# A change to a kernel

A Trainium2 kernel in raw Bass. Each change is traced through the code before it is run; then its result is given, and at the end why.

## The inputs

The reference program's inputs, by name, type and shape:

~~~text
x: float32 [100000, 64]
src: int32 [50000]
dst: int32 [50000]
edge_type_8: int32 [50000]
node_type_4: int32 [100000]
L0_gnn_k_lin: float32 [4, 64, 64]
L0_gnn_q_lin: float32 [4, 64, 64]
L0_gnn_v_lin: float32 [4, 64, 64]
L0_gnn_a_lin: float32 [4, 64, 64]
L0_gnn_rel_att: float32 [8, 64, 64]
L0_gnn_rel_msg: float32 [8, 64, 64]
L0_gnn_rel_pri: float32 [8]
L0_gnn_skip: float32 [4]
L1_gnn_proj_cosim: float32 [64, 64]
L1_gnn_W_ffn: float32 [64, 64]
L1_gnn_b_ffn: float32 [64]
L2_gnn_W0: float32 [64, 128]
L2_gnn_b0: float32 [128]
L2_gnn_W1: float32 [128, 64]
L2_gnn_b1: float32 [64]
L3_gnn_Wq: float32 [64, 64]
L3_gnn_bq: float32 [64]
L3_gnn_Wk: float32 [64, 64]
L3_gnn_bk: float32 [64]
L3_gnn_Wv: float32 [64, 64]
L3_gnn_bv: float32 [64]
L3_gnn_Wo: float32 [64, 64]
L3_gnn_bo: float32 [64]
L3_gnn_Wf: float32 [64, 64]
L3_gnn_bf: float32 [64]
L3_gnn_gamma: float32 [64]
L3_gnn_beta: float32 [64]
~~~

## The kernel

This version passes the check below. Parts that the changes do not touch are left out, as marked.

~~~python
from contextlib import ExitStack
import numpy as np
import concourse.bass as bass
from concourse import mybir
P = 128
D = 64
NODES = 100000
EDGES = 50000
GE = 512
TU = GE // P
U = 3
NG = -(-EDGES // (GE * U)) * U
EP = NG * GE
CH = EP // P
GN = 1024
RN = GN // P
NP = NG * GN
PADN = NODES
TW = 68
FAR = 8388608.0
BIG = 1.7e38
# ... lines 22 to 27 stand in the diff
ACT = mybir.ActivationFunctionType
AX = mybir.AxisListType.X
CONST_COLS = [("ident", 128), ("ones", 128), ("heads", 128), ("types", 4), ("rels", 4), ("less_rels", 4), ("eps", 1)]
# ... lines 31 to 46 left out
class Step:
    def __init__(self, n, k, s, u):
        self.n, self.k, self.s, self.u = n, k, s, u
    def back(self, lag):
        return Step(self.n - lag, self.k + (self.s - lag) // self.u, (self.s - lag) % self.u, self.u)
    def on(self):
        return not isinstance(self.n, int) or 0 <= self.n < NG
    def first(self):
# ... lines 55 to 58 left out
def wait(eng, sem, value, passed=None):
    if isinstance(value, int) and value <= 0:
        return
    eng.wait_ge(sem, value)
    if passed is not None and not isinstance(value, int):
        eng.sem_inc(passed, 1)
class Chain:
    def __init__(self, eng, sem, step, per):
        self.eng, self.sem, self.base, self.per, self.i = eng, sem, step.n * per, per, 0
# ... lines 68 to 72 left out
    def put(self, ins):
        self.i += 1
        assert self.i <= self.per
        ins.then_inc(self.sem, 1)
# ... lines 77 to 80 left out
class Norm:
    def __init__(self, sb, sem, name, rows):
        self.rows = rows
        self.sum = sb(f"{name}_sum", [P, rows], F32)
        self.cent = sb(f"{name}_cent", [P, rows, D], F32)
        self.sq = sb(f"{name}_sq", [P, rows, D], F32)
        self.ss = sb(f"{name}_ss", [P, rows], F32)
        self.std = sb(f"{name}_std", [P, rows], F32)
        self.rstd = sb(f"{name}_rstd", [P, rows], F32)
        self.centered = sem(f"{name}_centered")
        self.squared = sem(f"{name}_squared")
        self.summed = sem(f"{name}_summed")
        self.rooted = sem(f"{name}_rooted")
        self.chain = sem(f"{name}_chain")
    def over(self, small):
        return small[:, :].unsqueeze(2).broadcast_to([P, self.rows, D])
    def total(self, v, x):
        return v.tensor_reduce(self.sum[:, :], x, AX, ALU.add)
    def shift(self, v, x):
        v.scalar_tensor_tensor(out=self.cent[:, :, :], in0=self.over(self.sum), scalar=-1.0 / D, in1=x,
                               op0=ALU.mult, op1=ALU.add).then_inc(self.centered, 1)
# ... lines 102 to 104 left out
    def square(self, a, st):
        a.wait_ge(self.centered, st.n + 1)
        wait(a, self.summed, st.n)
        a.activation(self.sq[:, :, :], self.cent[:, :, :], ACT.Square).then_inc(self.squared, 1)
    def sum_squares(self, a, st):
        a.wait_ge(self.centered, st.n + 1)
# ... lines 111 to 126 left out
class Scope:
    def __init__(self, nc, ctx, tag):
        self.nc, self.ctx, self.tag, self.used = nc, ctx, tag, []
        ctx.callback(self.clear)
# ... lines 131 to 134 left out
    def sb(self, name, shape, dt=F32):
        return self.ctx.enter_context(self.nc.sbuf_tensor(f"{self.tag}_{name}", shape, dt))
    def ps(self, name, shape, dt=F32):
        return self.ctx.enter_context(self.nc.psum_tensor(f"{self.tag}_ps_{name}", shape, dt))
    def sem(self, name):
        self.used.append(self.nc.alloc_semaphore(f"{self.tag}_s_{name}"))
        return self.used[-1]
# ... lines 142 to 153 left out
def build(nc, x, node_type, src_idx, dst_idx, etype_row, dst_row, chunk_id, edge_id, consts, weights, out):
# ... lines 155 to 163 left out
    e.SD = dram("sd", [EP, D])
# ... lines 165 to 171 left out
    e.logit = dram("logit", [EP])
    e.alpha = dram("alpha", [EP])
    e.first_edge = dram("first_edge", [EP])
    with ExitStack() as ctx:
        keep = Scope(nc, ctx, "keep")
        e.pe_passed, e.sp_passed, e.pool_passed = [keep.sem(f"{n}_passed") for n in ("pe", "sp", "pool")]
        e.cst = keep.sb("consts", [P, CONST_W])
        e.wts = keep.sb("weights", [P, WEIGHT_W])
        e.C = {n: e.cst[:, a:b] for n, (a, b) in CONST_AT.items()}
# ... lines 181 to 187 left out
        e.gather0 = keep.sb("gather0", [P, NG, 2 * TU], I32)
# ... lines 189 to 195 left out
        e.idxsd = keep.sb("idxsd", [P, CH], I32)
        e.idx2 = keep.sb("idx2", [P, CH], I32)
# ... lines 198 to 209 stand in the diff
    UT = 9
    NB = -(-CH // P)
    with ExitStack() as ctx:
# ... lines 213 to 226 left out
        dstf = s.sb("dstf", [P, NG, TU])
        types = s.sb("types", [P, NG * RN], I32)
        row = [s.sb(f"row{i}", [P, RN, TW]) for i in range(UT)]
        xin = [s.sb(f"x{i}", [P, RN, D]) for i in range(UT)]
        pt = s.ps("pt", [P, P])
        pc = s.ps("pc", [P, 1])
        ps_major = [s.ps(f"major{i}", [P, CH]) for i in range(3)]
# ... lines 234 to 239 left out
        with nc.Block() as block:
# ... lines 241 to 271 left out
            def _(act):
# ... lines 273 to 280 left out
                for i in range(UT):
                    act.wait_ge(row_out[i], 16 * (NG // UT))
# ... lines 283 to 347 left out
            def _(pe):
                wait(pe, loaded, 80, e.pe_passed)
                wait(pe, local_done, 1, e.pe_passed)
                pe.transpose(pt[0:1, :], start[:, CH - 1:CH], e.C["ident"]).then_inc(turned, 1)
                wait(pe, row_done, 1, e.pe_passed)
                pe.matmul(pc[:, :], rows[0:1, 0:P], e.C["ones"][0:1, 0:1], start=True, stop=True).then_inc(carried, 1)
# ... lines 354 to 359 left out
class Dense:
    PARTS = 4
    def __init__(self, s, e, first, count, tight=False):
        self.s, self.e, self.first, self.count, self.tight = s, e, first, count, tight
        slots = lambda name: [s.sb(f"d{name}_{i}", [P, RN, D]) for i in range(U)]
        one = lambda name: s.sb(f"d{name}", [P, RN, D])
        self.xin, self.x2b, self.h2, self.x3, self.h3, self.x4 = [slots(n) for n in ("x", "x2b", "h2", "x3", "h3", "x4")]
        self.x2, self.hx, self.f1 = one("x2"), one("hx"), one("f1")
        self.h2t, self.h3t = s.sb("dh2t", [P, GE]), s.sb("dh3t", [P, GE])
        self.hid = s.sb("dhid", [P, 2, GE])
        self.ps_t2 = s.ps("dt2", [P, GE])
        self.ps_t3 = self.ps_t2 if tight else s.ps("dt3", [P, GE])
        self.ps_hid = [s.ps("dhid0", [P, GE])]
        self.ps_hid.append(self.ps_hid[0] if tight else s.ps("dhid1", [P, GE]))
        self.ps_m, self.ps_h = s.ps("dm", [P, RN, D]), s.ps("dh", [P, RN, 2, D])
        self.n2, self.n3, self.n4 = s.norm("dn2", RN), s.norm("dn3", RN), s.norm("dn4", RN)
        self.x_in, self.h2_out, self.h3_out, self.x4_out = [s.sems(n) for n in ("dxi", "dh2o", "dh3o", "dx4o")]
        (self.x2_done, self.x2b_done, self.h2_done, self.x3_done, self.h3_done, self.hx_done, self.x4_done, self.f1_done,
         self.g1_done) = [s.sem(n) for n in ("dx2", "dx2b", "dh2", "dx3", "dh3", "dhx", "dx4", "df1", "dg1")]
        self.t2, self.t2_kept, self.hid_ready, self.hid_kept, self.m_ready = [
            s.sem(n) for n in ("dt2", "dt2k", "dhidr", "dhidk", "dmr")]
        self.t3, self.t3_kept, self.h_ready = [s.sem(n) for n in ("dt3", "dt3k", "dhr")]
        self.rows = lambda b: b.unsqueeze(1).broadcast_to([P, RN, D])
# ... lines 383 to 386 left out
    def steps(self):
        return self.count + 4
    def sync(self, sp, st):
        if self.on(st):
            wait(sp, self.x2b_done, st.n - (U - 1), self.e.sp_passed)
            sp.dma_start(self.xin[st.s][:, :, :], node_rows(self.e.x, self.at(st))).then_inc(self.x_in[st.s], 16)
        b = st.back(2)
        if self.on(b):
            wait(sp, self.h2_done, b.n + 1, self.e.sp_passed)
            sp.dma_start(node_rows(self.e.U2, self.at(b) + EP), self.h2[b.s][:, :, :]).then_inc(self.h2_out[b.s], 16)
        b = st.back(4)
        if self.on(b):
            wait(sp, self.h3_done, b.n + 1, self.e.sp_passed)
            sp.dma_start(node_rows(self.e.U3, self.at(b) + EP), self.h3[b.s][:, :, :]).then_inc(self.h3_out[b.s], 16)
        b = st.back(6)
        if self.on(b):
            wait(sp, self.x4_done, b.n + 1, self.e.sp_passed)
            sp.dma_start(node_rows(self.e.out, self.at(b)), self.x4[b.s][:, :, :]).then_inc(self.x4_out[b.s], 16)
    def sync_end(self, sp):
        for sems in (self.h2_out, self.h3_out, self.x4_out):
            for i in range(U):
                wait(sp, sems[i], 16 * len(range(i, self.count, U)), self.e.sp_passed)
    def vector(self, v, st, part):
        e, d, f, g = self.e, st, st.back(2), st.back(4)
        n2, n3, n4 = self.n2, self.n3, self.n4
        if part == 0:
# ... lines 413 to 419 left out
            if self.on(f):
                v.wait_ge(self.x3_done, f.n + 1)
                n3.total(v, self.x3[f.s][:, :, :]).then_inc(n3.chain, 1)
            if self.on(d):
                v.wait_ge(self.x_in[d.s], 16 * (d.k + 1))
                v.tensor_tensor(self.x2[:, :, :], self.xin[d.s][:, :, :], self.rows(e.relu_b[:, :]), ALU.add).then_inc(self.x2_done, 1)
        if part == 1:
# ... lines 427 to 436 left out
            if self.on(d):
                v.wait_ge(self.x2_done, d.n + 1)
                n2.total(v, self.x2[:, :, :]).then_inc(n2.chain, 1)
# ... lines 440 to 442 left out
        if part == 2:
            if self.on(f):
                n3.sumsq(v, f)
            if self.on(d):
                wait(v, self.x3_done, d.n - (U - 1))
                v.tensor_tensor(self.x2b[d.s][:, :, :], self.x2[:, :, :], self.rows(e.W["b1_row"]), ALU.add).then_inc(self.x2b_done, 1)
# ... lines 449 to 468 left out
    def scalar(self, a, st, part):
        e, d, f, g, d1, f1 = self.e, st, st.back(2), st.back(4), st.back(1), st.back(3)
        eps = e.C["eps"]
        def scale_rows(n, h, b, out, done):
            a.wait_ge(n.chain, 2 * b.n + 2)
            wait(a, out[b.s], 16 * b.k)
            for j in range(RN):
                m = a.activation(h[b.s][:, j, :], n.cent[:, j, :], ACT.Relu, scale=n.rstd[:, j:j + 1])
            m.then_inc(done, 1)
        if part == 0:
            if self.on(g):
                a.wait_ge(self.h_ready, g.n + 1)
                wait(a, self.n4.summed, g.n)
                a.activation(self.n4.sq[:, :, :], self.ps_h[:, :, 0, :], ACT.Square).then_inc(self.n4.squared, 1)
                self.n4.root(a, g, eps)
        if part == 1:
            if self.on(f):
                self.n3.square(a, f)
            if self.on(d1):
                a.wait_ge(self.t2, d1.n + 1)
                a.copy(self.h2t[:, :], self.ps_t2[:, :]).then_inc(self.t2_kept, 1)
            if self.on(f1):
                a.wait_ge(self.t3, f1.n + 1)
                a.copy(self.h3t[:, :], self.ps_t3[:, :]).then_inc(self.t3_kept, 1)
        if part == 2:
            if self.on(f):
                self.n3.root(a, f, eps)
            if self.on(d1):
                for half in range(2):
                    a.wait_ge(self.hid_ready, 2 * d1.n + half + 1)
                    a.activation(self.hid[:, half, :], self.ps_hid[half][:, :], ACT.Relu, bias=e.W["b0"]).then_inc(self.hid_kept, 1)
            if self.on(d):
                self.n2.square(a, d)
        if part == 3:
            if self.on(f):
                scale_rows(self.n3, self.h3, f, self.h3_out, self.h3_done)
            if self.on(d):
                self.n2.root(a, d, eps)
                scale_rows(self.n2, self.h2, d, self.h2_out, self.h2_done)
    def tensor(self, pe, st, part):
        e, d, f = self.e, st.back(1), st.back(3)
        passed = e.pe_passed
        def turn(ps, rows):
            for c in range(4):
                m = pe.transpose(ps[:, c * P:(c + 1) * P], rows[:, 2 * c:2 * c + 2, :].rearrange("p a f -> p (a f)"),
                                 e.C["ident"])
            return m
        if part == 0:
            if self.on(d):
                wait(pe, self.h2_done, d.n + 1, passed)
                wait(pe, self.t2_kept, d.n, passed)
# ... lines 520 to 532 stand in the diff
                    if self.tight:
                        wait(pe, self.hid_kept, 2 * d.n + half, passed)
                    else:
# ... lines 536 to 542 stand in the diff
                wait(pe, self.f1_done, f.n, passed)
                for bank in range(2):
                    pe.matmul(self.ps_h[:, 4 * bank:4 * bank + 4, :, :], e.C["ones"][0:1, :], self.e.bias_h[0:1, :, :, :],
# ... lines 546 to 550 left out
        if part == 3:
            if self.on(d):
# ... lines 553 to 556 left out
                    m = pe.matmul(self.ps_m[:, j, :], self.hid[:, a, c * P:(c + 1) * P], e.W["w1"],
                                  start=(j == 0), stop=(j == RN - 1), skip_group_check=True)
# ... lines 559 to 564 stand in the diff
        den = Dense(s, e, 0, count)
        ptr_out = s.sem("ptr_out")
        with nc.Block() as block:
            @block.gpsimd
            def _(pool):
                pairs = e.T0.rearrange("n (a b) -> (n a) b", b=2)
                for n in range(count):
                    wait(pool, den.x2_done, n, e.pool_passed)
                    for c in range(CH * n // count, CH * (n + 1) // count):
                        pool.indirect_dma_start(pairs, bass.IndirectOffsetOnAxis(ap=e.scat_ptr[:, c:c + 1], axis=0),
                                                e.ptr_pay[:, c, :], None, bounds_check=NP * TW // 2 - 1,
                                                oob_is_err=False).then_inc(ptr_out, 16)
                wait(pool, ptr_out, 16 * CH, e.pool_passed)
            @block.sync
            def _(sp):
                for n in range(count + 6):
                    den.sync(sp, den.step(n))
                den.sync_end(sp)
            @block.vector
            def _(v):
                for n in range(den.steps()):
                    for part in range(den.PARTS):
                        den.vector(v, den.step(n), part)
            @block.scalar
            def _(a):
                for n in range(den.steps()):
                    for part in range(den.PARTS):
                        den.scalar(a, den.step(n), part)
            @block.tensor
            def _(pe):
                for n in range(den.steps()):
                    for part in range(den.PARTS):
                        den.tensor(pe, den.step(n), part)
def scores(nc, e):
    with ExitStack() as ctx:
# ... lines 600 to 605 left out
        rest = s.sb("rest", [P, REST])
        rested = s.sem("rested")
# ... lines 608 to 612 left out
        prod = s.sb("prod", [D, GE])
        lmajor = s.sb("lmajor", [P, CH])
        lrows = s.sb("lrows", [P, NB, P])
        ps_t = s.ps("t", [P, 4, GE])
        ps_q, ps_kv, ps_r, ps_l = s.ps("q", [P, GE]), s.ps("kv", [P, GE]), s.ps("r", [D, GE]), s.ps("l", [P, TU])
        nrm = s.norm("n", R)
        gathered, et_in, h_out, xd_out, v_out = [s.sems(n) for n in ("g", "et", "ho", "xd", "vo")]
# ... lines 620 to 622 left out
        q_used, r_ready, kv_kept, prod_done, l_ready, l_kept = [s.sem(n) for n in ("qu", "rr", "kvk", "pd", "lr", "lk")]
        ptr_c = s.sem("ptr")
        with nc.Block() as block:
            @block.gpsimd
            def _(pool):
                def body(st):
# ... lines 629 to 633 left out
                    for u in range(R):
                        pool.indirect_dma_start(xg[i][:, u, :], None, e.T0,
                                                bass.IndirectOffsetOnAxis(ap=e.gather0[:, b.n, u:u + 1], axis=0),
                                                bounds_check=NP - 1, oob_is_err=False).then_inc(gathered[i], 16)
                        wait(pool, rested, b.n * R + u)
                        pool.memset(rest[:, :], 0.0).then_inc(rested, 1)
                run_groups(pool, body, U, 0)
            @block.sync
            def _(sp):
                def body(st):
                    if st.on():
                        wait(sp, q_used, st.n - (U - 1), e.sp_passed)
                        sp.dma_start(et[st.s][:, :], over_parts(e.etype_row, st.n * GE, P)).then_inc(et_in[st.s], 16)
                        wait(sp, gathered[st.s], 16 * R * (st.k + 1), e.sp_passed)
                        sp.dma_start(edge_rows(e.XD, st.n * GE, TW), xg[st.s][:, TU:R, :]).then_inc(xd_out[st.s], 16)
                    b = st.back(1)
                    if b.on():
                        wait(sp, h_done, b.n + 1, e.sp_passed)
                        sp.dma_start(edge_rows(e.U1, b.n * GE + EP), hid[b.s][:, 0:TU, :]).then_inc(h_out[b.s], 16)
# ... lines 653 to 662 left out
                for sems in (xd_out, h_out, v_out):
                    for i in range(U):
                        wait(sp, sems[i], 16 * (NG // U), e.sp_passed)
            @block.vector
            def _(v):
                def body(st):
# ... lines 669 to 673 left out
                    if st.on():
                        v.wait_ge(gathered[st.s], 16 * R * (st.k + 1))
# ... lines 676 to 688 left out
                    if g.on():
# ... lines 690 to 692 left out
                        v.tensor_tensor(prod[:, :], ps_r[:, :], kv[g.s][0:D, :], ALU.mult).then_inc(prod_done, 1)
# ... lines 694 to 785 left out
def softmax(nc, e):
    with ExitStack() as ctx:
# ... lines 788 to 796 left out
        ps_a, ps_b, ps_c = s.ps("a", [1, P]), s.ps("b", [1, P]), s.ps("c", [P, 1])
# ... lines 798 to 800 left out
        with nc.Block() as block:
# ... lines 802 to 827 left out
            def _(v):
# ... lines 829 to 833 left out
                def seg_scan(i, val, pre, x, is_max):
                    rev = slice(None, None, -1 if i % 2 else 1)
                    same = e.segn if i % 2 else e.segc
# ... lines 837 to 891 left out
def attend(nc, e):
    with ExitStack() as ctx:
# ... lines 894 to 897 left out
        same = [s.sb(f"same{i}", [D, GE]) for i in range(U)]
# ... lines 899 to 902 left out
        agg = [s.sb(f"agg{i}", [D, GE]) for i in range(U)]
# ... lines 904 to 909 left out
        ps_m, ps_y, ps_t = [s.ps(f"m{i}", [D, GE]) for i in range(U)], s.ps("y", [P, TU, 4, D]), s.ps("t", [P, GE])
        nrm = s.norm("n", TU)
        v_in, et_in, al_in, same_in, xd_in, h_out, xh_out = [s.sems(n) for n in ("v", "et", "al", "sa", "xd", "ho", "xho")]
        vx_low, vx_high, m_ready, am_done, agg_done, y_ready, y_sel, y2_done, y1_done, x1_done, h_done, turned, kept, oh_done, eq_off, eq_done = [
            s.sem(n) for n in ("vxl", "vxh", "mr", "am", "ag", "yr", "ys", "y2", "y1", "x1", "h", "tu", "kept", "oh", "eo", "ed")]
        with nc.Block() as block:
# ... lines 916 to 959 left out
            def _(v):
                def body(st):
# ... lines 962 to 990 left out
                    if b.on():
# ... lines 992 to 994 left out
                        wait(v, agg_done, b.n)
# ... lines 996 to 1003 left out
                    if b.on():
# ... lines 1005 to 1007 left out
                        v.tensor_tensor_scan(agg[i][:, :], same[i][:, :], am[:, :],
                                             0.0 if b.first() else agg[(i - 1) % U][:, GE - 1:GE],
                                             ALU.mult, ALU.add).then_inc(agg_done, 1)
                run_groups(v, body, U, 5)
            @block.scalar
            def _(a):
                def body(st):
                    g, t = st.back(5), st.back(6)
                    if t.on():
# ... lines 1017 to 1019 left out
                        a.copy(xh[t.s][:, :], ps_t[:, :]).then_inc(kept, 1)
# ... lines 1021 to 1027 left out
                    if st.on():
# ... lines 1029 to 1035 left out
                        a.activation(eq[i][:, :, :], eq[i][:, :, :], ACT.Relu, bias=e.C["ones"][:, 0:1], scale=-1.0).then_inc(eq_done, 1)
# ... lines 1037 to 1039 left out
                for sems in (h_out, xh_out):
                    for i in range(U):
                        a.wait_ge(sems[i], 16 * (NG // U))
            @block.tensor
            def _(pe):
                def body(st):
# ... lines 1046 to 1053 left out
                    if t.on():
                        wait(pe, h_done, t.n + 1, e.pe_passed)
                        wait(pe, kept, t.n, e.pe_passed)
                        for u in range(TU):
                            m = pe.transpose(ps_t[:, u * P:(u + 1) * P], hx[t.s][:, u, :], e.C["ident"])
                        m.then_inc(turned, 1)
                    if f.on():
                        wait(pe, agg_done, f.n + 1, e.pe_passed)
                        wait(pe, y_sel, f.n, e.pe_passed)
                        for u in range(TU):
                            m = pe.matmul(ps_y[:, u, :, :], agg[f.s][:, u * P:(u + 1) * P],
# ... lines 1065 to 1068 left out
def gather(pool, table, idx_all, gat, gathered, st, pos, rows, rest=None, rested=None):
    i = st.s
    for u in range(TU):
        c = pos * TU + u
        pool.indirect_dma_start(gat[i][:, u, :], None, table,
                                bass.IndirectOffsetOnAxis(ap=idx_all[:, c:c + 1], axis=0),
                                bounds_check=rows - 1, oob_is_err=False).then_inc(gathered[i], 16)
# ... lines 1076 to 1082 stand in the diff
        hd = [s.sb(f"hd{i}", [D, GE]) for i in range(U)]
        same = [s.sb(f"same{i}", [D, GE]) for i in range(U)]
        lastv = s.sb("lastv", [D, GE])
        hb = [s.sb(f"hb{i}", [D, GE]) for i in range(U)]
        prod = [s.sb(f"prod{i}", [D, GE]) for i in range(U)]
        diff = s.sb("diff", [D, GE])
# ... lines 1089 to 1091 left out
        sdr = [s.sb(f"sdr{i}", [P, TU, D]) for i in range(U)]
        nacc = s.sb("nacc", [P, 2, NG])
# ... lines 1094 to 1102 stand in the diff
        p_ready, relu_done, c_ready, c_kept, b_ready, b_kept, sq1, sq2 = [
            s.sem(n) for n in ("pr", "rd", "cr", "ck", "br", "bk", "sq1", "sq2")]
        cleared, fin, tot_done, n_ready, gate_done, rooted, clip_done = [
            s.sem(n) for n in ("clr", "fin", "td", "nr", "gd", "rt", "cl")]
        pos = lambda st: st.n * -1 + (NG - 1)
        with nc.Block() as block:
            @block.gpsimd
            def _(pool):
                def body(st):
                    wait(pool, turned, st.n - (U - 1), e.pool_passed)
                    wait(pool, sq1, st.n - (U - 1), e.pool_passed)
                    gather(pool, e.U1, e.idx1, hs, gathered, st, pos(st), 2 * EP)
                run_groups(pool, body, U, 0)
            @block.sync
            def _(sp):
                def body(st):
                    if st.on():
# ... lines 1120 to 1122 left out
                        sp.dma_start(same[i][:, :], over_parts(e.same_next, at, D)).then_inc(same_in[i], 16)
                    b = st.back(4)
# ... lines 1125 to 1131 stand in the diff
            def _(v):
                v.memset(nacc[D:P, :, :], 0.0).then_inc(cleared, 1)
                def body(st):
                    b = st.back(1)
# ... lines 1136 to 1142 stand in the diff
                        v.wait_ge(same_in[i], 16 * (st.k + 1))
                        v.scalar_tensor_tensor(out=lastv[:, :], in0=same[i][:, :], scalar=-1.0, in1=hd[i][:, :],
                                               op0=ALU.add, op1=ALU.mult).then_inc(last_done, 1)
                    if b.on():
                        v.wait_ge(diff_done, b.n + 1)
                        v.tensor_tensor_scan(sd[b.s][:, ::-1], same[b.s][:, ::-1], diff[:, ::-1],
                                             0.0 if b.first() else sd[(b.s - 1) % U][:, 0:1],
                                             ALU.mult, ALU.add).then_inc(sd_done, 1)
                    if st.on():
                        v.wait_ge(last_done, st.n + 1)
                        wait(v, sq2, st.n - (U - 1))
                        v.tensor_tensor_scan(hb[i][:, ::-1], same[i][:, ::-1], lastv[:, ::-1],
# ... lines 1155 to 1166 stand in the diff
                    ins.then_inc(fin, 1)
                    v.wait_ge(fin, n[0])
                v.wait_ge(sq1, NG)
                v.wait_ge(sq2, NG)
# ... lines 1171 to 1175 left out
                v.wait_ge(c_kept, NG)
# ... lines 1177 to 1181 left out
            def _(a):
                def body(st):
                    b = st.back(2)
                    if b.on():
                        a.wait_ge(p_ready, b.n + 1)
                        a.activation(act[:, :], ps_p[:, :], ACT.Relu).then_inc(relu_done, 1)
                    if st.on():
                        a.wait_ge(gathered[st.s], 16 * TU * (st.k + 1))
                        wait(a, sq1, st.n)
                        a.activation(junk_s[:, :, :], hs[st.s][:, :, :], ACT.Square,
                                     accum_out=nacc[:, 0, bass.ds(st.n, 1)]).then_inc(sq1, 1)
                    if b.on():
                        a.wait_ge(b_ready, b.n + 1)
                        wait(a, sd_out[b.s], 16 * b.k)
                        a.copy(sdr[b.s][:, :, :], ps_b[:, :, :]).then_inc(b_kept, 1)
                    if st.on():
                        a.wait_ge(hb_done, st.n + 1)
                        wait(a, sq2, st.n)
                        a.activation(junk_d[:, :], hb[st.s][:, :], ACT.Square,
                                     accum_out=nacc[0:D, 1, bass.ds(st.n, 1)]).then_inc(sq2, 1)
# ... lines 1202 to 1209 stand in the diff
                a.activation(e.gate[:, :], e.gate[:, :], ACT.Exp).then_inc(gate_done, 1)
            @block.tensor
            def _(pe):
                def body(st):
                    b = st.back(2)
                    if b.on():
                        wait(pe, prod_done, b.n + 1, e.pe_passed)
                        wait(pe, relu_done, b.n, e.pe_passed)
# ... lines 1218 to 1248 stand in the diff
        x1 = [s.sb(f"x1{i}", [D, GE]) for i in range(U)]
        agg = [s.sb(f"agg{i}", [D, GE]) for i in range(U)]
# ... lines 1251 to 1258 stand in the diff
            s.sem(n) for n in ("gm", "tu", "ag", "fr", "rd", "xd", "xr", "hd")]
        with nc.Block() as block:
            @block.gpsimd
# ... lines 1262 to 1268 stand in the diff
                def body(st):
                    b = st.back(1)
                    if b.on():
                        wait(sp, agg_done, b.n - (U - 1), e.sp_passed)
                        sp.dma_start(same[b.s][:, :], over_parts(e.same_prev, b.n * GE, D)).then_inc(same_in[b.s], 16)
# ... lines 1274 to 1277 left out
                    b = st.back(5)
# ... lines 1279 to 1285 stand in the diff
            def _(v):
                def body(st):
                    b, f, g = st.back(2), st.back(4), st.back(6)
# ... lines 1289 to 1307 stand in the diff
                        wait(v, x2_out[f.s], 16 * f.k)
                        wait(v, x_ready, f.n - (U - 1))
                        v.tensor_tensor(x2[f.s][:, :], ffn[f.s][:, :], x1[f.s][:, :], ALU.add).then_inc(x2_done, 1)
                    if g.on():
                        nrm.sumsq(v, g)
                    if st.on():
                        i = st.s
                        v.wait_ge(gathered[i], 16 * TU * (st.k + 1))
                        wait(v, turned, st.n - (U - 1))
                        v.tensor_tensor(gm[i][:, :, :], gat[i][:, :, :],
                                        e.gate[:, bass.ds(st.n * TU, TU)].unsqueeze(2).broadcast_to([P, TU, D]),
                                        ALU.mult).then_inc(gm_done, 1)
                    if g.on():
                        nrm.recip(v, c, g)
# ... lines 1322 to 1328 stand in the diff
                    b, g = st.back(3), st.back(6)
                    if g.on():
                        nrm.square(a, g)
                        nrm.root(a, g, e.C["eps"])
                    if b.on():
                        a.wait_ge(f_ready, b.n + 1)
                        wait(a, x2_done, b.n - (U - 1))
                        a.activation(ffn[b.s][:, :], ps_f[:, :], ACT.Relu, bias=e.W["bffn"][0:D, :]).then_inc(relu_done, 1)
# ... lines 1337 to 1343 stand in the diff
            def _(pe):
                def body(st):
                    d, f, x = st.back(1), st.back(3), st.back(5)
# ... lines 1347 to 1355 stand in the diff
                        wait(pe, relu_done, f.n, e.pe_passed)
# ... lines 1357 to 1367 stand in the diff
        rest = s.sb("rest", [P, REST])
        rested = s.sem("rested")
        gat = [s.sb(f"gat{i}", [P, TU, D]) for i in range(U)]
        own = [s.sb(f"own{i}", [P, TU, D]) for i in range(U)]
        same = [s.sb(f"same{i}", [D, GE]) for i in range(U)]
        x2 = [s.sb(f"x2{i}", [D, GE]) for i in range(U)]
        agg = [s.sb(f"agg{i}", [D, GE]) for i in range(U)]
# ... lines 1375 to 1379 left out
        ps_t = [s.ps(f"t{i}", [D, GE]) for i in range(U)]
        ps_o, ps_1, ps_2, ps_x, ps_h = (s.ps("o", [D, GE]), s.ps("h1", [P, GE]), s.ps("h2", [D, GE]),
                                        s.ps("x", [P, TU, D]), s.ps("h", [P, GE]))
        last = s.sb("last", [P, CH])
        nrm = s.norm("n", TU)
        gathered, own_in, same_in, x2_in, h_out, xh_out = [s.sems(n) for n in ("g", "own", "sa", "x2", "ho", "xo")]
        t_ready, o_ready, agg_done, hh_done, h1_ready, hid_done, h2_ready, x3_done = [
            s.sem(n) for n in ("tr", "or", "ag", "hh", "h1", "hid", "h2", "x3")]
        x_ready, x_kept, h_done, hx_turned, kept, last_done = [s.sem(n) for n in ("xr", "xk", "hd", "ht", "kp", "ld")]
        with nc.Block() as block:
# ... lines 1390 to 1396 left out
            def _(sp):
                def body(st):
                    if st.on():
# ... lines 1400 to 1402 left out
                        wait(sp, agg_done, st.n - (U - 1), e.sp_passed)
                        sp.dma_start(same[i][:, :], over_parts(e.same_prev, at, D)).then_inc(same_in[i], 16)
                    b = st.back(2)
                    if b.on():
                        wait(sp, x3_done, b.n - (U - 1), e.sp_passed)
                        sp.dma_start(x2[b.s][:, :], e.X2T[:, bass.ds(b.n * GE, GE)]).then_inc(x2_in[b.s], 16)
                run_groups(sp, body, U, 2)
            @block.vector
            def _(v):
                v.tensor_scalar(last[:, :], e.scat_ptr[:, :], FAR, None, ALU.is_lt).then_inc(last_done, 1)
                v.wait_ge(last_done, 1)
                def body(st):
# ... lines 1415 to 1432 left out
                    if b.on():
# ... lines 1434 to 1436 left out
                        v.tensor_tensor_scan(agg[i][:, :], same[i][:, :], ps_t[i][:, :],
                                             0.0 if b.first() else agg[(i - 1) % U][:, GE - 1:GE],
                                             ALU.mult, ALU.add).then_inc(agg_done, 1)
                    if g.on():
                        nrm.sumsq(v, g)
                    if b.on():
                        v.wait_ge(agg_done, b.n + 1)
                        v.wait_ge(o_ready, b.n + 1)
                        wait(v, h1_ready, b.n - (U - 1))
                        v.tensor_tensor(hh[i][:, :], ps_o[:, :], agg[i][:, :], ALU.add).then_inc(hh_done, 1)
# ... lines 1447 to 1453 left out
            def _(a):
# ... lines 1455 to 1475 left out
                for sems in (h_out, xh_out):
                    for i in range(U):
                        a.wait_ge(sems[i], 16 * (NG // U))
            @block.tensor
            def _(pe):
                def body(st):
# ... lines 1482 to 1492 left out
                    if st.on():
                        i = st.s
                        wait(pe, gathered[i], 16 * TU * (st.k + 1), e.pe_passed)
                        wait(pe, agg_done, st.n - (U - 1), e.pe_passed)
# ... lines 1497 to 1516 left out
def heads(nc, e):
    with ExitStack() as ctx:
        s = Scope(nc, ctx, "hd")
        gat = [s.sb(f"gat{i}", [P, TU, D]) for i in range(U)]
        xl = [s.sb(f"xl{i}", [P, GE]) for i in range(U)]
        same = [s.sb(f"same{i}", [P, GE]) for i in range(U)]
# ... lines 1523 to 1526 left out
        prod = s.sb("prod", [D, GE])
# ... lines 1528 to 1537 left out
        ps_t, ps_q, ps_k, ps_v, ps_s = s.ps("t", [D, GE]), s.ps("q", [D, GE]), s.ps("k", [D, GE]), s.ps("v", [D, GE]), s.ps("s", [P, GE])
        ps_h = [s.ps(f"h{i}", [P, TU, 2 * D]) for i in range(U)]
        nrm = s.norm("n", TU)
        gathered, xl_in, same_in, x4_out = [s.sems(n) for n in ("g", "xl", "sa", "xo")]
# ... lines 1542 to 1718 left out
    put = lambda name, a: c.__setitem__((slice(0, a.shape[0]), slice(*CONST_AT[name])), a)
# ... lines 1720 to 1730 left out
    def put(name, a, row=0, col=0):
        a = np.asarray(a)
        at = WEIGHT_AT[name][0] + col
        w[row:row + a.shape[0], at:at + a.shape[1]] = a
# ... lines 1735 to 1805 left out
~~~

## The check

Each version is built for the chip and then run in the instruction-level simulator with its race detector on. The run must end, and the outputs must be finite and agree with the reference within bounds. A version can fail by a data race, a semaphore race, a deadlock, NaN or inf, wrong values, a read of memory that it has not written, or a refusal by the build. The simulator fills memory that was never written with NaN and refuses most reads of bytes that still belong to an earlier tile. The race detector takes semaphore waits and drains, with what follows from them, as order. Queue order serves between TensorE's matmuls and transposes, except in the row-tile case below; on another engine it does not order a compute instruction's write after an earlier compute instruction's read, whatever the distance. It also counts as data races, when nothing orders them, two engines on one PSUM bank and 32-partition quadrant, reads included; two matmuls from different row tiles of one tiling mode into one bank and quadrant; and two Pool instructions in which different Q7 cores both read or both write the same 16 partitions, the cores being counted from each operand's start partition. A wait on an engine's compute instruction covers its earlier compute instructions. Most reads of SBUF or PSUM bytes last written under another tensor's name are refused, padding included.

## Change 1, to the kernel above

~~~diff
--- before.py
+++ after.py
@@ -22,6 +22,8 @@
 EPS = 1e-5
 LAST = 2
 REST = 128
+IN_DF = 22
+IN_PR = 23
 F32 = mybir.dt.float32
 I32 = mybir.dt.int32
 ALU = mybir.AluOpType
@@ -198,12 +200,12 @@
         e.segc = keep.sb("segc", [P, CH])
         e.segn = keep.sb("segn", [P, CH])
         tables(nc, e, dst_row, chunk_id, edge_id, src_idx, dst_idx, node_type, consts, weights)
-        dense(nc, e, NG)
+        dense(nc, e, NG - IN_DF - IN_PR)
         scores(nc, e)
         softmax(nc, e)
         attend(nc, e)
-        difference(nc, e)
-        propagate(nc, e)
+        difference(nc, e, NG - IN_DF - IN_PR, IN_DF)
+        propagate(nc, e, NG - IN_PR, IN_PR)
         mlp(nc, e)
         heads(nc, e)
 def tables(nc, e, dst_row, chunk_id, edge_id, src_idx, dst_idx, node_type, consts, weights):
@@ -520,13 +522,14 @@
                 if self.tight:
                     wait(pe, self.t3_kept, f.n, passed)
                 turn(self.ps_t2, self.h2[d.s]).then_inc(self.t2, 1)
+        if part == 1:
             if self.on(f):
                 wait(pe, self.h3_done, f.n + 1, passed)
                 wait(pe, self.t3_kept, f.n, passed)
                 if self.tight:
                     wait(pe, self.t2_kept, min(d.n + 1, self.count), passed)
                 turn(self.ps_t3, self.h3[f.s]).then_inc(self.t3, 1)
-        if part == 1:
+        if part == 2:
             if self.on(d):
                 wait(pe, self.t2_kept, d.n + 1, passed)
                 for half in range(2):
@@ -536,7 +539,6 @@
                         wait(pe, self.hid_kept, 2 * (d.n - 1) + half + 1, passed)
                     pe.matmul(self.ps_hid[half][:, :], e.W["w0"][64 * half:64 * half + 64, :],
                               self.h2t[64 * half:64 * half + 64, :], start=True, stop=True).then_inc(self.hid_ready, 1)
-        if part == 2:
             if self.on(f):
                 wait(pe, self.t3_kept, f.n + 1, passed)
                 wait(pe, self.hx_done, f.n, passed)
@@ -559,6 +561,23 @@
                 m.then_inc(self.m_ready, 1)
     def step(self, n):
         return Step(n, n // U, n % U, U)
+class Hosted:
+    def __init__(self, den):
+        self.den = den
+    def beside(self, emit, n):
+        step, part = n // Dense.PARTS, n % Dense.PARTS
+        if step < self.den.steps():
+            emit(self.den.step(step), part)
+    def rest(self, emit, n):
+        for n in range(n, self.den.steps() * Dense.PARTS):
+            self.beside(emit, n)
+    def sync(self, sp, n):
+        if n % Dense.PARTS == 0 and n // Dense.PARTS < self.den.count + 6:
+            self.den.sync(sp, self.den.step(n // Dense.PARTS))
+    def sync_rest(self, sp, n):
+        for n in range(n, (self.den.count + 6) * Dense.PARTS):
+            self.sync(sp, n)
+        self.den.sync_end(sp)
 def dense(nc, e, count):
     with ExitStack() as ctx:
         s = Scope(nc, ctx, "den")
@@ -1076,7 +1095,7 @@
         if rest is not None:
             wait(pool, rested, st.n * TU + u)
             pool.memset(rest[:, :], 0.0).then_inc(rested, 1)
-def difference(nc, e):
+def difference(nc, e, first, count):
     with ExitStack() as ctx:
         s = Scope(nc, ctx, "df")
         hs = [s.sb(f"hs{i}", [P, TU, D]) for i in range(U)]
@@ -1094,9 +1113,11 @@
         ntot = s.sb("ntot", [P, 2])
         nsq = s.sb("nsq", [P, 2])
         scale = s.sb("scale", [P, 1])
-        ps_t = [s.ps(f"t{i}", [D, GE]) for i in range(U)]
-        ps_p, ps_c, ps_b = s.ps("p", [D, GE]), s.ps("c", [P, TU]), s.ps("b", [P, TU, D])
-        ps_n = s.ps("n", [P, 2])
+        ps_t, ps_p, ps_bcn = s.ps("t", [D, GE]), s.ps("p", [D, GE]), s.ps("bcn", [P, GE])
+        ps_b = ps_bcn[:, 0:TU * D].rearrange("p (u f) -> p u f", f=D)
+        ps_c, ps_n = ps_bcn[:, TU * D:TU * D + TU], ps_bcn[:, TU * D + TU:TU * D + TU + 2]
+        hosted = Hosted(Dense(s, e, first, count, tight=True))
+        den = hosted.den
         gathered, hd_in, same_in, sd_out = [s.sems(n) for n in ("g", "hd", "sa", "so")]
         turned, last_done, hb_done, prod_done, diff_done, sd_done = [
             s.sem(n) for n in ("tu", "ld", "hb", "pd", "dd", "sdd")]
@@ -1125,7 +1146,9 @@
                     if b.on():
                         wait(sp, b_kept, b.n + 1, e.sp_passed)
                         sp.dma_start(edge_rows(e.SD, pos(b) * GE), sdr[b.s][:, :, :]).then_inc(sd_out[b.s], 16)
+                    hosted.sync(sp, st.n)
                 run_groups(sp, body, U, 4)
+                hosted.sync_rest(sp, NG + 4)
                 for i in range(U):
                     wait(sp, sd_out[i], 16 * (NG // U), e.sp_passed)
             @block.vector
@@ -1136,7 +1159,7 @@
                     if b.on():
                         v.wait_ge(turned, b.n + 1)
                         wait(v, b_ready, b.n - (U - 1))
-                        v.tensor_tensor(diff[:, :], ps_t[b.s][:, :], hb[b.s][:, :], ALU.subtract).then_inc(diff_done, 1)
+                        v.tensor_tensor(diff[:, :], ps_t[:, :], hb[b.s][:, :], ALU.subtract).then_inc(diff_done, 1)
                     if st.on():
                         i = st.s
                         v.wait_ge(hd_in[i], 16 * (st.k + 1))
@@ -1155,12 +1178,14 @@
                                              0.0 if st.first() else hb[(i - 1) % U][:, 0:1],
                                              ALU.mult, ALU.subtract).then_inc(hb_done, 1)
                     if b.on():
-                        v.tensor_tensor(prod[b.s][:, :], ps_t[b.s][:, :], hb[b.s][:, :], ALU.mult).then_inc(prod_done, 1)
+                        v.tensor_tensor(prod[b.s][:, :], ps_t[:, :], hb[b.s][:, :], ALU.mult).then_inc(prod_done, 1)
                     if st.on():
                         v.wait_ge(hb_done, st.n + 1)
                     if b.on():
                         v.wait_ge(sd_done, b.n + 1)
+                    hosted.beside(lambda step, part: den.vector(v, step, part), st.n)
                 run_groups(v, body, U, 1)
+                hosted.rest(lambda step, part: den.vector(v, step, part), NG + 1)
                 n = [0]
                 def link(ins):
                     n[0] += 1
@@ -1202,8 +1227,10 @@
                     if b.on():
                         a.wait_ge(c_ready, b.n + 1)
                         a.copy(e.gate[:, bass.ds(pos(b) * TU, TU)], ps_c[:, :]).then_inc(c_kept, 1)
+                    hosted.beside(lambda step, part: den.scalar(a, step, part), st.n)
                 a.wait_ge(cleared, 1)
                 run_groups(a, body)
+                hosted.rest(lambda step, part: den.scalar(a, step, part), NG + LAST)
                 a.wait_ge(n_ready, 1)
                 a.activation(nsq[:, :], ps_n[:, :], ACT.Sqrt).then_inc(rooted, 1)
                 a.wait_ge(clip_done, 1)
@@ -1218,31 +1245,32 @@
                         pe.matmul(ps_p[:, :], e.W["proj"][0:D, :], prod[b.s][:, :], start=True, stop=True).then_inc(p_ready, 1)
                         wait(pe, sd_done, b.n + 1, e.pe_passed)
                         wait(pe, b_kept, b.n, e.pe_passed)
+                        wait(pe, c_kept, b.n, e.pe_passed)
                         for u in range(TU):
                             m = pe.transpose(ps_b[:, u, :], sd[b.s][:, u * P:(u + 1) * P], e.C["ident"][0:D, 0:D])
                         m.then_inc(b_ready, 1)
                     if st.on():
                         i = st.s
                         wait(pe, gathered[i], 16 * TU * (st.k + 1), e.pe_passed)
-                        wait(pe, prod_done, st.n - (U - 1), e.pe_passed)
+                        wait(pe, prod_done, st.n, e.pe_passed)
                         for u in range(TU):
-                            m = pe.transpose(ps_t[i][:, u * P:(u + 1) * P], hs[i][:, u, :], e.C["ident"])
+                            m = pe.transpose(ps_t[:, u * P:(u + 1) * P], hs[i][:, u, :], e.C["ident"])
                         m.then_inc(turned, 1)
                     if b.on():
                         wait(pe, relu_done, b.n + 1, e.pe_passed)
-                        wait(pe, c_kept, b.n, e.pe_passed)
+                        wait(pe, b_kept, b.n + 1, e.pe_passed)
                         for u in range(TU):
                             m = pe.matmul(ps_c[:, u:u + 1], act[:, u * P:(u + 1) * P], e.C["ones"][0:D, 0:1],
                                           start=(u == 0), stop=(u == TU - 1), skip_group_check=True)
                         m.then_inc(c_ready, 1)
+                    hosted.beside(lambda step, part: den.tensor(pe, step, part), st.n)
                 run_groups(pe, body)
+                hosted.rest(lambda step, part: den.tensor(pe, step, part), NG + LAST)
                 wait(pe, tot_done, 1, e.pe_passed)
                 pe.matmul(ps_n[:, :], e.C["ones"], ntot[:, :], start=True, stop=True).then_inc(n_ready, 1)
-def propagate(nc, e):
+def propagate(nc, e, first, count):
     with ExitStack() as ctx:
         s = Scope(nc, ctx, "pr")
-        rest = s.sb("rest", [P, REST])
-        rested = s.sem("rested")
         gat = [s.sb(f"gat{i}", [P, TU, D]) for i in range(U)]
         gm = [s.sb(f"gm{i}", [P, TU, D]) for i in range(U)]
         same = [s.sb(f"same{i}", [D, GE]) for i in range(U)]
@@ -1251,8 +1279,9 @@
         ffn = [s.sb(f"ffn{i}", [D, GE]) for i in range(U)]
         x2 = [s.sb(f"x2{i}", [D, GE]) for i in range(U)]
         h2 = [s.sb(f"h2{i}", [P, TU, D]) for i in range(U)]
-        ps_t, ps_x = [s.ps(f"t{i}", [D, GE]) for i in range(U)], [s.ps(f"x{i}", [P, TU, D]) for i in range(U)]
-        ps_f = s.ps("f", [D, GE])
+        ps_t, ps_f, ps_x = s.ps("t", [D, GE]), s.ps("f", [D, GE]), s.ps("x", [P, TU, D])
+        hosted = Hosted(Dense(s, e, first, count, tight=True))
+        den = hosted.den
         nrm = s.norm("n", TU)
         gathered, same_in, x1_in, x2_out, h2_out = [s.sems(n) for n in ("g", "sa", "x1", "x2", "h2")]
         gm_done, turned, agg_done, f_ready, relu_done, x2_done, x_ready, h_done = [
@@ -1262,7 +1291,7 @@
             def _(pool):
                 def body(st):
                     wait(pool, gm_done, st.n - (U - 1), e.pool_passed)
-                    gather(pool, e.SD, e.idxsd, gat, gathered, st, st.n, EP, rest, rested)
+                    gather(pool, e.SD, e.idxsd, gat, gathered, st, st.n, EP)
                 run_groups(pool, body, U, 0)
             @block.sync
             def _(sp):
@@ -1279,7 +1308,9 @@
                     if b.on():
                         wait(sp, x2_done, b.n + 1, e.sp_passed)
                         sp.dma_start(e.X2T[:, bass.ds(b.n * GE, GE)], x2[b.s][:, :]).then_inc(x2_out[b.s], 16)
+                    hosted.sync(sp, st.n)
                 run_groups(sp, body, U, 5)
+                hosted.sync_rest(sp, NG + 5)
                 for i in range(U):
                     wait(sp, x2_out[i], 16 * (NG // U), e.sp_passed)
             @block.vector
@@ -1289,19 +1320,19 @@
                     c = Chain(v, nrm.chain, g, 2)
                     if g.on():
                         v.wait_ge(x_ready, g.n + 1)
-                        c.put(nrm.total(v, ps_x[g.s][:, :, :]))
+                        c.put(nrm.total(v, ps_x[:, :, :]))
                     if b.on():
                         i = b.s
                         v.wait_ge(turned, b.n + 1)
                         v.wait_ge(same_in[i], 16 * (b.k + 1))
                         wait(v, agg_done, b.n)
                         wait(v, f_ready, b.n - (U - 1))
-                        v.tensor_tensor_scan(agg[i][:, :], same[i][:, :], ps_t[i][:, :],
+                        v.tensor_tensor_scan(agg[i][:, :], same[i][:, :], ps_t[:, :],
                                              0.0 if b.first() else agg[(i - 1) % U][:, GE - 1:GE],
                                              ALU.mult, ALU.add).then_inc(agg_done, 1)
                     if g.on():
                         c.join()
-                        nrm.shift(v, ps_x[g.s][:, :, :])
+                        nrm.shift(v, ps_x[:, :, :])
                     if f.on():
                         v.wait_ge(relu_done, f.n + 1)
                         v.wait_ge(x1_in[f.s], 16 * (f.k + 1))
@@ -1322,7 +1353,9 @@
                         wait(v, h2_out[g.s], 16 * g.k)
                         nrm.relu_to(v, h2[g.s][:, :, :]).then_inc(h_done, 1)
                         c.end()
+                    hosted.beside(lambda step, part: den.vector(v, step, part), st.n)
                 run_groups(v, body, U, 6)
+                hosted.rest(lambda step, part: den.vector(v, step, part), NG + 6)
             @block.scalar
             def _(a):
                 def body(st):
@@ -1337,7 +1370,9 @@
                     if g.on():
                         a.wait_ge(h_done, g.n + 1)
                         a.dma_start(edge_rows(e.U2, g.n * GE), h2[g.s][:, :, :]).then_inc(h2_out[g.s], 16)
+                    hosted.beside(lambda step, part: den.scalar(a, step, part), st.n)
                 run_groups(a, body, U, 6)
+                hosted.rest(lambda step, part: den.scalar(a, step, part), NG + 6)
                 for i in range(U):
                     a.wait_ge(h2_out[i], 16 * (NG // U))
             @block.tensor
@@ -1347,9 +1382,9 @@
                     if d.on():
                         i = d.s
                         wait(pe, gm_done, d.n + 1, e.pe_passed)
-                        wait(pe, agg_done, d.n - (U - 1), e.pe_passed)
+                        wait(pe, agg_done, d.n, e.pe_passed)
                         for u in range(TU):
-                            m = pe.transpose(ps_t[i][:, u * P:(u + 1) * P], gm[i][:, u, :], e.C["ident"])
+                            m = pe.transpose(ps_t[:, u * P:(u + 1) * P], gm[i][:, u, :], e.C["ident"])
                         m.then_inc(turned, 1)
                     if f.on():
                         wait(pe, agg_done, f.n + 1, e.pe_passed)
@@ -1357,11 +1392,13 @@
                         pe.matmul(ps_f[:, :], e.W["ffnT"][0:D, :], agg[f.s][:, :], start=True, stop=True).then_inc(f_ready, 1)
                     if x.on():
                         wait(pe, x2_done, x.n + 1, e.pe_passed)
-                        wait(pe, nrm.centered, x.n - (U - 1), e.pe_passed)
+                        wait(pe, nrm.centered, x.n, e.pe_passed)
                         for u in range(TU):
-                            m = pe.transpose(ps_x[x.s][:, u, :], x2[x.s][:, u * P:(u + 1) * P], e.C["ident"][0:D, 0:D])
+                            m = pe.transpose(ps_x[:, u, :], x2[x.s][:, u * P:(u + 1) * P], e.C["ident"][0:D, 0:D])
                         m.then_inc(x_ready, 1)
+                    hosted.beside(lambda step, part: den.tensor(pe, step, part), st.n)
                 run_groups(pe, body, U, 5)
+                hosted.rest(lambda step, part: den.tensor(pe, step, part), NG + 5)
 def mlp(nc, e):
     with ExitStack() as ctx:
         s = Scope(nc, ctx, "ml")
~~~

### Trace

1. Hunks in order.
   - Constants `IN_DF = 22`, `IN_PR = 23`.
   - Calls: `dense(nc, e, NG - IN_DF - IN_PR)`, with first and count given to `difference` and `propagate`.
   - `Dense.tensor`: the t3 turn moves to part 1, the hid matmuls to part 2.
   - New `Hosted` class: which parts are emitted at which host trip.
   - `difference`: one `ps_t`; `ps_b`, `ps_c`, `ps_n` are slices of `ps_bcn`; a tight `Dense` is hosted; waits on `c_kept`, `b_kept` and `prod_done` change.
   - `propagate`: `rest` and `rested` go; single `ps_t` and `ps_x`; a tight `Dense` is hosted; waits on `agg_done` and `nrm.centered` tighten.

2. Coverage. 50000/1536 rounds up to 33, so NG = 99. The standalone part takes 54 groups (0..53), difference starts at 54 with 22, propagate at 76 with 23: 54+22+23 = 99, with no gap or overlap. `at` is left out, but it replaces no printed use and `self.first` is stored. The scatter split `CH * n // count` with count 54 ends at 396 = CH, so it is complete.

3. Do all hosted parts get emitted? In difference 22+4 = 26 steps make 104 parts. Vector bodies run 0..99 and `rest` starts at `NG + 1` = 100; scalar and tensor resume at 101. `beside` drops a step of 26 or more. SP needs 28 steps: trips 0..102, then `sync_rest` from 103 issues 104 and 108; step 27 stores x4 of group 21, the last. In propagate 27 steps make 108 parts; Vector and Scalar resume at 105, tensor at 104, and SP resumes at 104 up to step 28. All complete. `run_groups` itself is left out; the resume numbers and `n // Dense.PARTS` need it to call `body` with integer n, once per trip. `wait` also admits non-integers, so this stays a residual uncertainty.

4. PSUM space. Difference: t, p, bcn are 3 banks; tight Dense has dt2 1, dhid0 1, dm 8·64 fp32 = 1, dh 1024 fp32 = 2; total 8. Propagate: t, f, x plus 5 = 8. Does the 1 KiB `ps_x` push dt2 across a bank? The old propagate put three 1 KiB `ps_x` before `ps_f`, which would then have started at 9 KiB and straddled a bank under a 512-column matmul. That version passes, so tensors are bank aligned here. Exactly full, and it fits.

5. Shared `ps_bcn`. At PE trip n, group b = n-2: the turn into `ps_b` waits `b_kept` ≥ b and `c_kept` ≥ b, so Scalar has finished both reads of the earlier group. The `ps_c` matmuls wait `b_kept` ≥ b+1, after Scalar has read `ps_b`. Scalar reads `ps_c` after `c_ready`. No two engines meet in the bank. The `start` flag clears bits over the bank, as the Trainium skill's PSUM page states, but not data, and `ps_b` is already evacuated. Row tiles: `sd`, `act` and the identity slice all start at partition 0 with K = 64, so one row tile. `ps_n` comes after `tot_done`. All three are slices of one tensor's name, each written before it is read.

6. Can trip n in difference lock up? PE trip n waits `prod_done` ≥ n, that is group n-1, which Vector emits at its trip n after `turned` ≥ n, given by PE at trip n-1. Vector's `b_ready` need is n-3. For n = 0 the wait is skipped; n = 1 needs prod of group 0, from Vector trip 1, which needs only turned 1; n = 98 is alike. Scalar trip n waits b_ready before its copy, and PE waits that copy before c: Scalar's `hb_done` wait lies between its copy and c, and Vector gives hb at trip n. No cycle. Both `diff` and `prod` read `ps_t` before the `prod_done` increment, and a wait on prod covers diff.

7. Propagate's single buffers. PE trip n, d = n-1, waits `agg_done` ≥ n-1: Vector trip n scans group n-2, whose `turned` came from PE trip n-1. x = n-5 waits `centered` ≥ n-5: Vector trip n shifts group n-6, whose `x_ready` came from PE trip n-1. That shift precedes the relu wait. At n = 5, centered ≥ 0 is skipped; at n = 103 (group 98) Vector trip 103 shifts group 97. `total` and `shift` both precede the increment. No overwrite and no cycle.

8. Tight t2/t3. Step s: the t2 turn of d = s-1 waits `t3_kept` ≥ s-3, so h3t of group s-4, the last t3 in that bank, is copied. In part 1 the t3 turn of f = s-3 waits `t2_kept` ≥ s, which Scalar gives in part 1 before it waits on t3. When d is past the end, `min` stops at 22, the total of `t2_kept`. The last t3 at s = 24 waits 22. Fits.

9. Tight hid. Half 0 reads weight rows 0:64, half 1 rows 64:128, both into `dhid0`: is this two row tiles in one bank, warned of in the Trainium skill's PSUM page? Half 1 waits `hid_kept` ≥ 2d+1, which follows Scalar's read of half 0, which follows `hid_ready`. Half 0 of the next group waits 2d+2. The semaphore orders them, so this closes.

10. Part moves. PE's emitted sequence is still t2, t3, hid, f, m, so the standalone dense stream does not change. Reads of `h2t`, `h3t` and `hid` stay covered: Scalar overwrites each only after a later PE increment.

11. Interleaving. Hosted part n follows host trip n on each engine. PE part 1 waits Scalar part 1 at the same trip; Scalar's host trip n needs `c_ready` from PE's host trip n, already issued. PE part 2 waits `hx_done` and `f1_done` of the previous group; the lines that raise them are left out. Even if one came at Vector part 3, Vector host trip n+1 needs `turned` from PE trip n only, already issued. SP at trip 4m waits h2 of step m-2 and x2b of group m-3, older trips. No printed cycle.

12. Memory. Dense adds about 18·2 + 6 + 4 + 4 + 12.4 = 62 KiB beside roughly 46 KiB in difference and less in propagate; together far below 208 KiB with a modest keep set. Semaphores: Dense 12+9+5+3+15 = 44, difference about 33, under the 256 on the core, of which some are reserved. Names carry a `d` prefix and do not collide in the printed lists.

13. Removed `rest`: each `memset` only paced the gathers, and `rested` goes with it. The slot in `gat` is still guarded by `wait(pool, gm_done, st.n - (U - 1), ...)`; `difference` gathers without it.

14. DRAM order. U2 node rows lie at `+ EP`, apart from propagate's edge rows; U3 and out have no printed reader in these two stages. `sync_end` waits every output DMA before the block closes.

15. Forecast: no fault found. The riskiest new access is the two row tiles in `dhid0`, closed by `wait(pe, self.hid_kept, 2 * d.n + half, passed)`; next is `ps_bcn`, closed by the `b_kept` and `c_kept` waits. The left-out `run_groups` and Vector parts keep some doubt. The version is expected to pass.

Verdict before the run: it passes the check (chance of passing: 76 in 100).

### Result

The version passed the check. It also gave the right result on a Trainium2 chip.

## Why change 1 passed

A near version deadlocked:

~~~text
DeadlockException: Deadlock detected!
simulate(): machine quiescent with 14 timeline(s) still parked — deadlock:
  Core 0: PE waits for ACT, ACT waits for PE.
  Core 0: PE is stuck at I-38560 (Matmult, kernel.py:515): df_s_dt2k (Sem140) is 2 and must be >= 3. ACT I-36271 (TensorCopy, kernel.py:491) would add 1, but comes 10 instructions after I-36255, where ACT is stuck; 19 more instructions would add to it.
  Core 0: ACT is stuck at I-36255 (Activation, kernel.py:1211): df_s_pr (Sem165) is 11 and must be >= 12. PE I-38566 (Matmult, kernel.py:1244) would add 1, but comes 5 instructions after I-38560, where PE is stuck; 87 more instructions would add to it.
[cut]
~~~

From that version to this one:

~~~diff
--- before.py
+++ after.py
@@ -523,4 +523,5 @@
                     wait(pe, self.t3_kept, f.n, passed)
                 turn(self.ps_t2, self.h2[d.s]).then_inc(self.t2, 1)
+        if part == 1:
             if self.on(f):
                 wait(pe, self.h3_done, f.n + 1, passed)
~~~

The weakest place is the tight hosted `Dense`: PE's t3 turn waits `wait(pe, self.t2_kept, min(d.n + 1, self.count), passed)`, and Scalar raises `t2_kept` only in part 1, emitted after Scalar's host body of that trip. The added `if part == 1:` puts the turn after PE's host body of the same trip.

The near version kept the turn in part 0. Its PE needs `df_s_dt2k` ≥ 3, so d.n = 2, step 3, part 0: host trip 12, where PE's host work was b = 10, bringing `df_s_pr` to 11. Scalar makes the third t2 copy in part 1 of step 3, trip 13, but the host body of trip 13 (b = 11) first waits `p_ready` ≥ 12. PE would issue that matmul only in trip 13, behind the stuck turn. These are the message's values: 2 against 3, 11 against 12, each releasing instruction behind the other engine's stuck one.

Now PE issues the `ps_p` matmul for b = 11 and the rest of trip 13's host work before the turn, so Scalar passes and copies t2 before it waits on t3. The deciding rule comes from the code and message: PE's hosted wait must not need a Scalar part that follows host work PE has yet to issue.

The trace in hindsight. The forecast was right. Step 11 decided it: "PE part 1 waits Scalar part 1 at the same trip", with PE's host work already issued; step 8 supplied the order inside Scalar's part 1. Two clauses leave waits out and are false as written. Step 6 says that Vector trip 1 "needs only turned 1", but before the `prod` of group 0 that trip also waits `hd_in` and `same_in` of group 1. Step 11 says "needs `turned` from PE trip n only". In `difference`, Vector trip n+1 also waits `hd_in`, `same_in`, `b_ready` and `sq2` ≥ n-1; in `propagate` it also waits `x_ready`, `same_in`, `relu_done` and `gathered`, among others. None of these makes a cycle with the printed lines. Steps 2, 3, 11 and 12 leaned on left-out lines (`at`, `run_groups`, the Vector parts, the space sum), and step 13's pacing purpose was inferred. The pass settles the doubts over the left-out lines for this build; the purpose of the removed memsets stays an inference.

To carry over. When a second pipeline's parts are emitted between a host's trips on in-order engines, place each cross-engine wait no earlier than the trip where its producer runs, or check that the waiting engine has already issued what the producer's host body needs.
